# A change to a kernel

A Trainium2 kernel in raw Bass for eight cores. Each change is traced through the code before it is run; then its result is given, and at the end why.

## The inputs

The reference program's inputs, by name, type and shape, before any split over the cores:

~~~text
L0_attn_x: float32 [8, 2048, 1024]
L0_attn_time_decay: float32 [1024]
L0_attn_time_first: float32 [1024]
L0_attn_time_mix_k: float32 [1, 1, 1024]
L0_attn_time_mix_v: float32 [1, 1, 1024]
L0_attn_time_mix_r: float32 [1, 1, 1024]
L0_attn_W_k: float32 [1024, 1024]
L0_attn_W_v: float32 [1024, 1024]
L0_attn_W_r: float32 [1024, 1024]
L0_attn_W_o: float32 [1024, 1024]
L0_ffn_wqkv: float32 [2, 1024, 1536]
L0_ffn_q_scale: float32 [2, 64]
L0_ffn_k_scale: float32 [2, 64]
L0_ffn_wo: float32 [2, 512, 1024]
L0_ffn_ln_g: float32 [2, 1024]
L0_ffn_ln_b: float32 [2, 1024]
L0_ffn_w1: float32 [2, 1024, 5460]
L0_ffn_b1: float32 [2, 5460]
L0_ffn_w2: float32 [2, 2730, 1024]
L0_ffn_b2: float32 [2, 1024]
~~~

## The kernel

This version passes the check below. Parts that the changes do not touch are left out, as marked.

~~~python
import math
import numpy as np
from contextlib import ExitStack
import concourse.bass as bass
import concourse.mybir as mybir
from concourse.bass_utils import run_bass_kernel_spmd
F32 = mybir.dt.float32
BF16 = mybir.dt.bfloat16
AF = mybir.ActivationFunctionType
ALU = mybir.AluOpType
AX = mybir.AxisListType
T = 2048
D = 1024
CH = 8
NCORES = 8
HEADS = 8
DH = 64
INNER = 512
HID = 2730
NJ = 22
NSLOT = 44
WIN = 512
FT = 512
NF = T // FT
NT = T // 128
# ... lines 26 to 31 stand in the diff
    base = (2.0 * i + 0.4 * 64.0) / (1.4 * 64.0)
    t = np.arange(T, dtype=np.float64)
    ang = t[:, None] * inv_freq[None, :]
    power = (t - T // 2) / float(WIN // 2)
    scl = base[None, :] ** power[:, None]
    cos = np.cos(ang)
    sin = np.sin(ang)
    def mk(tabc, tabs):
        cs = np.concatenate([tabc, tabc], 1)
        sn = np.concatenate([-tabs, tabs], 1)
        return cs, sn
    csq, snq = mk(cos * scl * 8.0, sin * scl * 8.0)
    csk, snk = mk(cos / scl, sin / scl)
    rot = np.concatenate([csq, csk, snq, snk], 1)
    rot = np.ascontiguousarray(rot, np.float32)
    cbf = {}
    segsbf = []
    def addbf(name, arr):
        cbf[name] = np.asarray(arr, np.float32)
        segsbf.append(name)
    addbf("ident", np.eye(128, dtype=np.float32))
    a = np.arange(128)[:, None]
    j = np.arange(128)[None, :]
    addbf("maskA", np.where(j >= a, 0.0, NEG))
    addbf("maskB", np.where(j <= a, 0.0, NEG))
    resident = ["ident", "maskA", "maskB"]
    return cbf, segsbf, rot, resident
def _pack(cdict, order):
    offs = {}
    cols = 0
    for nm in order:
        a = cdict[nm].reshape(128, -1)
        offs[nm] = (cols, a.shape[1])
# ... lines 65 to 73 left out
        self.sem = sem
# ... lines 75 to 82 left out
    def at(self, *name):
        return self.table.get(name, 1) if self.dry else self.table[name]
# ... lines 85 to 91 left out
def build(nc):
    dt = lambda nm, shp, k=None: (nc.dram_tensor(nm, shp, F32, kind=k)
                                  if k else nc.dram_tensor(nm, shp, F32)).ap()
    x_h = dt("x", [T, D], "ExternalInput")
    out_h = dt("out", [T, D], "ExternalOutput")
# ... lines 97 to 102 left out
    wkT_h = dt("wkT", [D, D], "ExternalInput")
    wvT_h = dt("wvT", [D, D], "ExternalInput")
    wrT_h = dt("wrT", [D, D], "ExternalInput")
    woT_h = dt("woT", [D, D], "ExternalInput")
    wqkv_h = dt("wqkv", [2, D, 1536], "ExternalInput")
    wof_h = dt("wof", [2, INNER, D], "ExternalInput")
    w1i_h = dt("w1i", [2, D, NSLOT * 128], "ExternalInput")
    w2p_h = dt("w2p", [2, NJ * 128, D], "ExternalInput")
    x1_h = nc.dram_tensor("x1", [T, D], BF16).ap()
    ya_h = dt("ya", [T + 1, D])
    yb_h = dt("yb", [T + 1, D])
    b2r_h = dt("b2r", [2, D], "ExternalInput")
    es = ExitStack()
    with es:
        sem = lambda nm: es.enter_context(nc.semaphore(nm))
        pe_done, dve_done, act_done, pool_done = (
            Done(sem("pe_done")), Done(sem("dve_done")),
            Done(sem("act_done")), Done(sem("pool_done")))
        ENGINES = (pe_done, dve_done, act_done, pool_done)
        smw_in, cbf_in, zero_out = sem("smw_in"), sem("cbf_in"), sem("zero_out")
# ... lines 123 to 132 left out
        ya_out = [[sem(f"ya{l}{k}_out") for k in range(3)] for l in range(2)]
# ... lines 134 to 155 left out
        WK = fsb("WK", [128, CH, D], BF16)
        WV = fsb("WV", [128, CH, D], BF16)
        WR = fsb("WR", [128, CH, D], BF16)
        WO = fsb("WO", [128, CH, D], BF16)
        XA = fsb("XA", [128, 2, D], F32)
        XB = fsb("XB", [128, 2, D], F32)
        HT = fsb("HT", [128, 2, D], BF16)
        H = fsb("H", [128, 2, CH, FT + 2], BF16)
        DX = fsb("DX", [128, CH, FT], BF16)
        XK = fsb("XK", [128, CH, FT], BF16)
        XV = fsb("XV", [128, CH, FT], BF16)
        XR = fsb("XR", [128, CH, FT], BF16)
        WKVR = fsb("WKVR", [128, 2, CH, FT], BF16)
# ... lines 169 to 173 left out
        SG = fsb("SG", [128, 2, 2, FT], BF16)
        RG = fsb("RG", [128, 2, 2, FT], BF16)
        VT = fsb("VT", [128, 2, 2, FT], BF16)
        BB = fsb("BB", [128, 2, FT + 2], BF16)
        AA = fsb("AA", [128, 2, FT + 2], BF16)
        UN = fsb("UN", [128, 2, FT], BF16)
        QD = fsb("QD", [128, 2, FT], F32)
        RQ = fsb("RQ", [128, 2, FT], BF16)
        Z = fsb("Z", [128, 2, D], F32)
        X1T = fsb("X1T", [128, 2, D], BF16)
        CPP = fsb("CPP", [128, CH], F32)
        CBB = fsb("CBB", [128, CH], BF16)
        CAA = fsb("CAA", [128, CH], BF16)
        NU = fsb("NU", [128, CH], F32)
        TM = fsb("TM", [128, 3, CH], F32)
        BS1 = fsb("BS1", [128, 12], F32)
        BS2 = fsb("BS2", [128, 12], F32)
        MV1 = fsb("MV1", [128, NT, 4], F32)
        MV2 = fsb("MV2", [128, 2, 4], F32)
        MV3 = fsb("MV3", [128, 2, 4], F32)
        ZJ = fsb("ZJ", [128, D], BF16)
        PK = front.enter_context(nc.psum_tensor("pk", [128, 2048], F32))
        PR = front.enter_context(nc.psum_tensor("pr", [128, 1024], F32))
        PO = front.enter_context(nc.psum_tensor("po", [128, 1024], F32))
        front.close()
        class Attn:
            def __init__(self, l):
                pa = ExitStack()
                asb = lambda nm, shp, dty: pa.enter_context(
                    nc.sbuf_tensor(nm + f"_l{l}", shp, dty))
                self.WQKV = asb("WQKV", [128, CH, 1536], BF16)
                asb("W1HOLE", [128, 32768], BF16)
                self.WOF = asb("WOF", [128, 4, D], BF16)
# ... lines 207 to 229 stand in the diff
                pa.close()
            def bank(self, b):
                return self.PS[:, 512 * b:512 * b + 512]
            def slot(self, hp):
                return 1536 if hp == 3 else 0
            def score(self, hp):
                return self.PS[:, self.slot(hp):self.slot(hp) + 1280]
            def spare(self, hp):
                o = self.slot(hp) + 1280
                return self.PS[:, o:o + 256].bitcast(BF16)
            def qkv(self, n, i):
                return self.bank(i if n == 0 else 3 + i)
            def wo(self, half):
                return self.bank(3 + half)
            def hqt(self, n):
                return self.bank((2, 5, 7)[n]).bitcast(BF16)
            def qkt(self):
                return self.bank(5).bitcast(BF16)
            def ptr(self):
                return self.bank(6).bitcast(BF16)
            def o(self):
                return self.bank(7)
        class Ffn:
            def __init__(self, l):
                pb = ExitStack()
                bsb = lambda nm, shp, dty: pb.enter_context(
                    nc.sbuf_tensor(nm + f"_l{l}", shp, dty))
                self.W1G = [None] * 6
                for g in (4, 5, 0, 1, 2, 3):
                    self.W1G[g] = bsb(f"W1G{g}", [128, CH, 1024 if g < 5 else 512], BF16)
                self.W2P = bsb("W2P", [128, NJ, 1024], BF16)
                self.HACT = bsb("HACT", [128, NJ, FT], BF16)
                self.HB = bsb("HB", [128, CH, FT], BF16)
                self.ZN = bsb("ZN", [128, 4, D], BF16)
                self.YL = bsb("YL", [128, 2, D], F32)
                self.YS = bsb("YS", [128, 3, D], F32)
                self.B2 = bsb("B2B", [128, D], F32)
                self.GE = bsb("GE", [128, 2, FT], BF16)
                self.X1 = bsb("X1T", [128, 2, D], BF16)
# ... lines 269 to 275 left out
                self.TP = [ps(f"tp{i}", 1024, BF16) for i in range(2)]
                pb.close()
        A, F = [], []
        for l in range(2):
            A.append(Attn(l))
            F.append(Ffn(l))
# ... lines 282 to 307 left out
        def tr_pe(pe, t):
# ... lines 309 to 312 left out
            for c in range(CH):
# ... lines 314 to 316 left out
        def gemm_pe(pe, dst, W, X, oc, *name):
            for kc in range(CH):
                i = pe.matmul(dst, W[:, kc, oc * 128:oc * 128 + 128], X[:, kc, :],
                              start=(kc == 0), stop=(kc == CH - 1))
            i.then_inc(pe_done.sem, pe_done.tick(*name))
        def out_pe(pe, g):
# ... lines 323 to 326 left out
            elif g == 13:
# ... lines 328 to 330 left out
            for half in range(2):
                for kc in range(CH):
                    i = pe.matmul(po(g)[:, 512 * half:512 * half + 512],
                                  WKVR[:, bb % 2, kc, tc * 128:tc * 128 + 128],
                                  WO[:, kc, 512 * half:512 * half + 512],
                                  start=(kc == 0), stop=(kc == CH - 1))
# ... lines 337 to 379 left out
        def hq_pe(pe, l, n):
            R = A[l]
            pe.wait_ge(yt_in[l][n % 4], 32 * (n // 4 + 1))
            for c in range(CH):
                i = pe.transpose(R.hqt(n)[:, c * 128:c * 128 + 128],
                                 R.YT[:, n % 4, c * 128:c * 128 + 128], cbf("ident"))
            i.then_inc(pe_done.sem, pe_done.tick("ht", l, n))
        def hq_half(pe, l, n, half):
            R = A[l]
            pe.wait_ge(yt_in[l][n % 4], 32 * (n // 4 + 1))
            qk_tr(pe, R.spare(1 + half), R.YT[:, n % 4, 512 * half:512 * half + 512])
        def qkv_pe(pe, l, n, w):
            R = A[l]
            if w == 0:
                pe.wait_ge(dve_done.sem, dve_done.at("hq", l, n, 1))
                if n == 2:
                    pe.wait_ge(dve_done.sem, dve_done.at("t2", l, 1, 1))
                    pe.wait_ge(act_done.sem, act_done.at("sq", l, 1, 0))
                elif n > 2:
                    pe.wait_ge(act_done.sem, act_done.at("ex", l, n - 3, 3, 1))
            for kc in range(CH):
                i = pe.matmul(R.qkv(n, w), R.HQ[:, n % 2, kc, :],
                              R.WQKV[:, kc, 512 * w:512 * w + 512],
                              start=(kc == 0), stop=(kc == CH - 1))
# ... lines 404 to 409 left out
        def score_pe(pe, l, n, hp):
            R = A[l]
            S = R.score(hp)
            ch = window(n)
            if hp == 0:
                pe.wait_ge(act_done.sem, act_done.at("kr", l, n))
                pe.wait_ge(act_done.sem, act_done.at("qz", l, n))
                if n:
                    pe.wait_ge(act_done.sem, act_done.at("ex", l, n - 1, 2, 1))
                    if n + 2 < NT:
                        pe.wait_ge(dve_done.sem, dve_done.at("hq", l, n + 2, 1))
                else:
                    pe.wait_ge(dve_done.sem, dve_done.at("t2", l, 0, 1))
                    pe.wait_ge(act_done.sem, act_done.at("sq", l, 0, 0))
                    pe.wait_ge(pool_done.sem, pool_done.at("qz", l, 1))
            elif hp == 1:
                pe.wait_ge(act_done.sem, act_done.at("ex", l, n, 0, 1))
                if n + 3 < NT:
                    hq_half(pe, l, n + 3, 0)
            elif hp == 2:
                pe.wait_ge(act_done.sem, act_done.at("ex", l, n, 1, 1))
# ... lines 431 to 433 left out
            else:
                if n:
                    pe.wait_ge(dve_done.sem, dve_done.at("ya", l, n - 1, 1))
                if n + 1 < NT:
                    pe.wait_ge(act_done.sem, act_done.at("kr", l, n + 1))
                if n == 0:
                    pe.wait_ge(dve_done.sem, dve_done.at("t2", l, 2, 1))
# ... lines 441 to 459 left out
        def ptr_pe(pe, l, n, hp, h):
            R = A[l]
            nk = len(window(n))
            u = 4 * n + hp
            pe.wait_ge(act_done.sem, act_done.at("ex", l, n, hp, h))
            if h:
                pe.wait_ge(act_done.sem, act_done.at("pt", l, n, hp, 0))
            elif u:
                pe.wait_ge(dve_done.sem, dve_done.at("pt", l, (u - 1) // 4, (u - 1) % 4, 1))
                if hp == 1 and n:
                    pe.wait_ge(act_done.sem, act_done.at("of", l, n - 1))
# ... lines 471 to 474 left out
            i.then_inc(pe_done.sem, pe_done.tick("tp", l, n, hp, h))
        def pv_pe(pe, l, n, hp):
            R = A[l]
# ... lines 478 to 480 left out
                    pe.wait_ge(dve_done.sem, dve_done.at("on", l, n - 1))
# ... lines 482 to 495 left out
        def ot_pe(pe, l, n):
            R = A[l]
            pe.wait_ge(dve_done.sem, dve_done.at("on", l, n))
# ... lines 499 to 502 left out
        def qkt_pe(pe, l, n):
            R = A[l]
            if n + 1 < NT:
                pe.wait_ge(act_done.sem, act_done.at("vr", l, n + 1))
            else:
                pe.wait_ge(act_done.sem, act_done.at("ex", l, n - 2, 3, 1))
            pe.wait_ge(pool_done.sem, pool_done.at("qn", l, n))
            qk_tr(pe, R.qkt()[:, 0:512], R.QKB[:, n % 2, 0:512])
            qk_tr(pe, R.qkt()[:, 512:1024], R.QKB[:, n % 2, 512:1024]
                  ).then_inc(pe_done.sem, pe_done.tick("qkt", l, n))
        def wo_pe(pe, l, n, half):
            R = A[l]
            if half == 0:
                pe.wait_ge(act_done.sem, act_done.at("of", l, n))
                if n + 3 < NT:
                    pe.wait_ge(dve_done.sem, dve_done.at("t2", l, n + 3, 1))
                    pe.wait_ge(act_done.sem, act_done.at("sq", l, n + 3, 0))
                else:
                    pe.wait_ge(act_done.sem, act_done.at("ex", l, n if n + 1 == NT else n, 3, 1))
# ... lines 522 to 526 left out
        def attn_pe(pe, l):
            R = A[l]
            for n in range(3):
                if l == 0:
                    if n == 0:
                        pe.wait_ge(dve_done.sem, dve_done.at("dd", NPS - 1))
                    elif n == 1:
# ... lines 534 to 542 left out
            qk_tr(pe, R.ptr()[:, 0:512], R.QKB[:, 0, 0:512])
            qk_tr(pe, R.ptr()[:, 512:1024], R.QKB[:, 0, 512:1024]
                  ).then_inc(pe_done.sem, pe_done.tick("qkt", l, 0))
            score_pe(pe, l, 0, 0)
            for n in range(NT):
                ahead = n + 2 < NT
                if ahead:
                    qkv_pe(pe, l, n + 2, 0)
                if n:
                    pv_pe(pe, l, n - 1, 3)
                ptr_pe(pe, l, n, 0, 0)
                ptr_pe(pe, l, n, 0, 1)
                score_pe(pe, l, n, 1)
                if ahead:
                    qkv_pe(pe, l, n + 2, 1)
                if n:
                    ot_pe(pe, l, n - 1)
                if ahead:
                    qkv_pe(pe, l, n + 2, 2)
                pv_pe(pe, l, n, 0)
                ptr_pe(pe, l, n, 1, 0)
                if n:
                    wo_pe(pe, l, n - 1, 0)
                if n + 1 < NT:
                    qkt_pe(pe, l, n + 1)
                score_pe(pe, l, n, 2)
                ptr_pe(pe, l, n, 1, 1)
                if n:
                    wo_pe(pe, l, n - 1, 1)
                score_pe(pe, l, n, 3)
                ptr_pe(pe, l, n, 2, 0)
                pv_pe(pe, l, n, 1)
                ptr_pe(pe, l, n, 2, 1)
                if n + 1 < NT:
# ... lines 577 to 609 stand in the diff
                        pe.wait_ge(dve_done.sem,
                                   dve_done.at("hact", l, fb, j - 2) if j >= 2
                                   else dve_done.at("hact", l, fb - 1, NJ - 2 + j))
                    for bank, s_ in ((R.BG[jp], 2 * j + 1), (R.BA[jp], 2 * j)):
                        for kc in range(CH):
                            i = pe.matmul(bank[:],
                                          R.W1G[j // 4][:, kc, s_ % 8 * 128:
                                                        s_ % 8 * 128 + 128],
                                          R.HB[:, kc, :], start=(kc == 0),
                                          stop=(kc == CH - 1))
                        i.then_inc(pe_done.sem,
                                   pe_done.tick("w1g" if s_ % 2 else "w1a", l, fb, j))
                if fb == 0:
                    pe.wait_ge(w2_in[l], 96)
                for tc in range(4):
                    for half in range(2):
                        first = tc == 0 and half == 0
                        if first:
                            pe.wait_ge(dve_done.sem, dve_done.at("hact", l, fb, NJ - 3))
                            if fb:
                                pe.wait_ge(dve_done.sem, dve_done.at("ys", l, fb - 1, 3, 0))
                        elif fb or tc:
                            pe.wait_ge(dve_done.sem,
                                       dve_done.at("ys", l, fb, tc - 1, half) if tc
                                       else dve_done.at("ys", l, fb - 1, 3, 1))
                        for j in range(NJ):
                            if first and j >= NJ - 2:
                                pe.wait_ge(dve_done.sem, dve_done.at("hact", l, fb, j))
                            i = pe.matmul(R.BY[half][:],
                                          R.HACT[:, j, tc * 128:tc * 128 + 128],
                                          R.W2P[:, j, half * 512:half * 512 + 512],
                                          start=(j == 0), stop=(j == NJ - 1))
                        i.then_inc(pe_done.sem, pe_done.tick("w2", l, fb, tc, half))
                    if tc < 2 and fb + 1 < NF:
                        zt_pe(pe, l, fb + 1, tc)
# ... lines 645 to 664 left out
        def z_v(v, g):
# ... lines 666 to 670 left out
            else:
                v.wait_ge(zero_out, 32)
# ... lines 673 to 818 left out
        def hq_v(v, l, n):
            R = A[l]
# ... lines 821 to 823 left out
            v.tensor_copy(R.HQ[:, n % 2, :, :],
                          R.hqt(n).rearrange("p (c n) -> p c n", c=8)
                          ).then_inc(dve_done.sem, dve_done.tick("hq", l, n, 1))
        def hqh_v(v, l, n, half):
            R = A[l]
            v.wait_ge(pe_done.sem, pe_done.at("s", l, n - 3, 1 + half))
            v.tensor_copy(R.HQ[:, n % 2, 4 * half:4 * half + 4, :],
                          R.spare(1 + half).rearrange("p (c n) -> p c n", c=4)
                          ).then_inc(dve_done.sem, dve_done.tick("hq", l, n, half))
        def rope_v(v, l, n, w):
            R = A[l]
            p = n % 2
            qk = R.qkv(n, w).rearrange("p (h d) -> p h d", h=8)
            t1 = R.T1[:, p, 512 * w:512 * w + 512].rearrange("p (h d) -> p h d", h=8)
            t2 = R.T2[:, p, 512 * w:512 * w + 512].rearrange("p (h d) -> p h d", h=8)
            rt = R.RT[:, n // 4 % 2, n % 4, :].rearrange("p (s w d) -> p s w d", s=2, w=2)
# ... lines 840 to 845 left out
            v.tensor_tensor(t1, qk, rt[:, 0, w].unsqueeze(1).to_broadcast([128, 8, 64]),
                            ALU.mult).then_inc(dve_done.sem, dve_done.tick())
            v.tensor_tensor(t2[:, :, 0:32], qk[:, :, 32:64],
                            rt[:, 1, w, 0:32].unsqueeze(1).to_broadcast([128, 8, 32]),
                            ALU.mult).then_inc(dve_done.sem, dve_done.tick())
            v.tensor_tensor(t2[:, :, 32:64], qk[:, :, 0:32],
                            rt[:, 1, w, 32:64].unsqueeze(1).to_broadcast([128, 8, 32]),
                            ALU.mult).then_inc(dve_done.sem, dve_done.tick("t2", l, n, w))
        def ss_v(v, l, n):
            R = A[l]
# ... lines 856 to 858 left out
            v.reduce_sum(R.SS[:, n % 2, :], R.SQ[:].rearrange("p (h d) -> p h d", h=16),
# ... lines 860 to 863 left out
        def max_v(v, l, n, hp):
            R = A[l]
# ... lines 866 to 868 left out
            if u >= 2:
                v.wait_ge(act_done.sem, act_done.at("ex", l, (u - 2) // 4, (u - 2) % 4, 1))
# ... lines 871 to 875 left out
        def pt_v(v, l, n, hp):
            R = A[l]
            nk = 128 * len(window(n))
            u = 4 * n + hp
            v.wait_ge(pe_done.sem, pe_done.at("tp", l, n, hp, 1))
# ... lines 881 to 884 left out
        def on_v(v, l, n):
            R = A[l]
            v.wait_ge(act_done.sem, act_done.at("ex", l, n, 3, 1))
            if n >= 2:
                v.wait_ge(dve_done.sem, dve_done.at("on", l, n - 2))
            v.reciprocal(R.RC[:, n % 2, :], R.SM[:, n % 2, :]
                         ).then_inc(dve_done.sem, dve_done.tick("rc", l, n))
            v.wait_ge(pe_done.sem, pe_done.at("pv", l, n, 3))
            v.wait_ge(dve_done.sem, dve_done.at("rc", l, n))
            v.tensor_tensor(R.OTK[:, n % 2, :].rearrange("p (h d) -> p h d", h=8),
                            R.o().rearrange("p (h d) -> p h d", h=8),
                            R.RC[:, n % 2, :].unsqueeze(2).to_broadcast([128, 8, 64]),
                            ALU.mult
                            ).then_inc(dve_done.sem, dve_done.tick("on", l, n))
        def ya_v(v, l, n, half):
            R = A[l]
            if half == 0:
                v.wait_ge(yr_in[l][n % 3], 16 * (n // 3 + 1))
            v.wait_ge(pe_done.sem, pe_done.at("wo", l, n, half))
            yr = R.YR[:, n % 3, half * 512:half * 512 + 512]
            v.tensor_tensor(yr, yr, R.wo(half), ALU.add
                            ).then_inc(dve_done.sem, dve_done.tick("ya", l, n, half))
        def attn_v(v, l):
            for n in range(3):
                hq_v(v, l, n)
                if n < 2:
                    rope_v(v, l, n, 0)
                    rope_v(v, l, n, 1)
                    ss_v(v, l, n)
            max_v(v, l, 0, 0)
            for n in range(NT):
                ahead = n + 2 < NT
                if n:
                    on_v(v, l, n - 1)
                pt_v(v, l, n, 0)
                if ahead:
                    rope_v(v, l, n + 2, 0)
                max_v(v, l, n, 1)
                if n + 3 < NT:
# ... lines 924 to 929 stand in the diff
                if n + 3 < NT:
                    hqh_v(v, l, n + 3, 1)
                pt_v(v, l, n, 1)
                if n:
                    ya_v(v, l, n - 1, 1)
                max_v(v, l, n, 3)
# ... lines 936 to 945 stand in the diff
            for h in range(2):
                v.wait_ge(dve_done.sem, dve_done.n)
                v.bn_stats(R.BS[:, k, 6 * h:6 * h + 6], src[:, 512 * h:512 * h + 512]
                           ).then_inc(dve_done.sem, dve_done.tick())
            v.wait_ge(dve_done.sem, dve_done.n)
            v.bn_aggr(R.MV[:, k, 0:2], R.BS[:, k, :]
                      ).then_inc(dve_done.sem, dve_done.tick(*name))
        def zs_v(v, l, fb, p):
            R = F[l]
            for k in range(2):
                v.wait_ge(yl_in[l][k], 32 * (2 * fb + p + 1))
                lnstat_v(v, R, R.YL[:, k, :], k, "zv", l, fb, 2 * p + k)
        def zn_v(v, l, fb, p):
            R = F[l]
            v.wait_ge(act_done.sem, act_done.at("zr", l, fb, p))
            if fb:
                v.wait_ge(pe_done.sem, pe_done.at("zt", l, fb - 1, p, 1))
            for k in range(2):
                v.wait_ge(dve_done.sem, dve_done.n)
                v.tensor_scalar(R.ZN[:, 2 * p + k, :], R.YL[:, k, :],
                                R.MV[:, k, 0:1], R.MV[:, k, 2:3],
                                ALU.subtract, ALU.mult
                                ).then_inc(dve_done.sem,
                                           dve_done.tick("zn", l, fb, 2 * p + k))
        def hb_v(v, l, fb, p):
            R = F[l]
            for half in range(2):
                v.wait_ge(pe_done.sem, pe_done.at("zt", l, fb, p, half))
                for cc in range(4):
# ... lines 975 to 992 stand in the diff
                    v.wait_ge(pe_done.sem, pe_done.at("w1a", l, fb, j))
                    v.wait_ge(act_done.sem, act_done.at("gelu", l, fb, j))
                    v.wait_ge(dve_done.sem, dve_done.n)
                    v.scalar_tensor_tensor(R.HACT[:, j, :], R.BA[jp][:],
                                           smw(f"b1i{l}")[:, 2 * j:2 * j + 1],
                                           R.GE[:, jp, :], ALU.add, ALU.mult
                                           ).then_inc(dve_done.sem,
                                                      dve_done.tick("hact", l, fb, j))
                    if fb + 1 < NF and j in (7, 15):
                        zs_v(v, l, fb + 1, j // 8)
                    if fb + 1 < NF and j in (9, 17):
                        zn_v(v, l, fb + 1, j // 8 - 1)
                for tc in range(4):
                    n = 4 * fb + tc
                    for half in range(2):
                        v.wait_ge(pe_done.sem, pe_done.at("w2", l, fb, tc, half))
                        v.wait_ge(pool_done.sem, pool_done.at("yb2", l, n))
                        v.wait_ge(dve_done.sem, dve_done.n)
                        ys = R.YS[:, n % 3, half * 512:half * 512 + 512]
                        v.tensor_tensor(ys, ys, R.BY[half][:], ALU.add
                                        ).then_inc(dve_done.sem,
                                                   dve_done.tick("ys", l, fb, tc, half))
                    if l == 1:
                        lnstat_v(v, R, R.YS[:, n % 3, :], 2 + n % 2, "fv", n)
                    if tc < 2 and fb + 1 < NF:
                        hb_v(v, l, fb + 1, tc)
                    if l == 1:
                        v.wait_ge(act_done.sem, act_done.at("fr", n))
                        v.wait_ge(dve_done.sem, dve_done.n)
                        v.tensor_scalar(R.YS[:, n % 3, :], R.YS[:, n % 3, :],
                                        R.MV[:, 2 + n % 2, 0:1],
                                        R.MV[:, 2 + n % 2, 2:3],
                                        ALU.subtract, ALU.mult
# ... lines 1026 to 1042 left out
        def ht_s(s, t):
# ... lines 1044 to 1048 left out
            s.activation(H[:, b % 2, :, 2 + tc * 128:2 + tc * 128 + 128],
                         rot(rot_t(t)).bitcast(BF16).rearrange("p (c n) -> p c n", c=CH),
                         AF.Copy).then_inc(act_done.sem, act_done.tick("ht", t))
        def sc_s(s, m, b):
# ... lines 1053 to 1055 left out
            for c in range(CH):
# ... lines 1057 to 1099 left out
        def y0_s(s, g):
# ... lines 1101 to 1108 left out
            s.activation(MV3[:, g % 2, 2:3], MV3[:, g % 2, 1:2], AF.Ln,
                         scale=1.0 / D, bias=smw("eps")
# ... lines 1111 to 1159 left out
        def sq_s(s, l, n, w):
            R = A[l]
# ... lines 1162 to 1164 left out
            s.activation(R.SQ[:, 512 * w:512 * w + 512], R.qkv(n, w), AF.Square
                         ).then_inc(act_done.sem, act_done.tick("sq", l, n, w))
        def vr_s2(s, l, n):
            R = A[l]
# ... lines 1169 to 1171 left out
        def rn_s(s, l, n):
            R = A[l]
# ... lines 1174 to 1181 left out
        def qk_src(l, n, o):
            src = (A[l].qkt() if n else A[l].ptr())[:, o:o + 512]
            return src.rearrange("p (c n) -> p c n", c=4)
        def qz_s(s, l, n):
            R = A[l]
# ... lines 1187 to 1191 left out
        def kr_s(s, l, n):
            R = A[l]
# ... lines 1194 to 1196 left out
        def ex_s(s, l, n, hp, h):
            R = A[l]
# ... lines 1199 to 1201 left out
            if h == 0:
                s.wait_ge(dve_done.sem, dve_done.at("nb", l, n, hp))
                if u >= 2:
                    s.wait_ge(pe_done.sem, pe_done.at("tp", l, (u - 2) // 4, (u - 2) % 4, 1))
# ... lines 1206 to 1209 left out
            s.activation(R.PRB[:, u % 2, h, 0:nk], S[:, 640 * h:640 * h + nk],
                         AF.Exp, bias=R.MX[:, u % 2, h:h + 1],
                         accum_out=R.SM[:, n % 2, 2 * hp + h:2 * hp + h + 1]
                         ).then_inc(act_done.sem, act_done.tick("ex", l, n, hp, h))
        def pt_s(s, l, n, hp):
            R = A[l]
            nk = 128 * len(window(n))
            u = 4 * n + hp
            s.wait_ge(pe_done.sem, pe_done.at("tp", l, n, hp, 0))
# ... lines 1219 to 1222 left out
        def of_s(s, l, n):
            R = A[l]
            s.wait_ge(pe_done.sem, pe_done.at("ot", l, n))
            if n >= 2:
                s.wait_ge(pe_done.sem, pe_done.at("wo", l, n - 2, 1))
            s.activation(R.OF[:, n % 2, :, :],
                         R.ptr()[:, 0:512].rearrange("p (c n) -> p c n", c=4), AF.Copy
                         ).then_inc(act_done.sem, act_done.tick("of", l, n))
        def attn_s(s, l):
            for n in range(2):
                sq_s(s, l, n, 0)
                sq_s(s, l, n, 1)
                vr_s2(s, l, n)
                rn_s(s, l, n)
            qz_s(s, l, 0)
            kr_s(s, l, 0)
            for n in range(NT):
                ahead = n + 2 < NT
                ex_s(s, l, n, 0, 0)
                ex_s(s, l, n, 0, 1)
                pt_s(s, l, n, 0)
                if ahead:
                    sq_s(s, l, n + 2, 0)
                    sq_s(s, l, n + 2, 1)
                if n:
                    of_s(s, l, n - 1)
                ex_s(s, l, n, 1, 0)
                if ahead:
                    vr_s2(s, l, n + 2)
                ex_s(s, l, n, 1, 1)
                pt_s(s, l, n, 1)
                if n + 1 < NT:
                    qz_s(s, l, n + 1)
# ... lines 1256 to 1261 stand in the diff
                if ahead:
                    rn_s(s, l, n + 2)
                pt_s(s, l, n, 3)
            of_s(s, l, NT - 1)
        def rstd_s(s, R, k, w, ready, *name):
            s.wait_ge(dve_done.sem, ready)
            s.wait_ge(act_done.sem, act_done.n)
            s.activation(R.MV[:, k:k + w, 2:3], R.MV[:, k:k + w, 1:2], AF.Ln,
                         bias=smw("eps")).then_inc(act_done.sem, act_done.tick())
            s.wait_ge(act_done.sem, act_done.n)
            s.activation(R.MV[:, k:k + w, 2:3], R.MV[:, k:k + w, 2:3], AF.Exp,
# ... lines 1273 to 1280 stand in the diff
                    s.wait_ge(pe_done.sem, pe_done.at("w1g", l, fb, j))
                    if fb or j >= 2:
                        s.wait_ge(dve_done.sem,
                                  dve_done.at("hact", l, fb, j - 2) if j >= 2
                                  else dve_done.at("hact", l, fb - 1, NJ - 2 + j))
                    s.wait_ge(act_done.sem, act_done.n)
                    s.activation(R.GE[:, jp, :], R.BG[jp][:], AF.Gelu,
                                 bias=smw(f"b1i{l}")[:, 2 * j + 1:2 * j + 2]
                                 ).then_inc(act_done.sem,
                                            act_done.tick("gelu", l, fb, j))
                    if fb + 1 < NF and j in (7, 15):
                        p = j // 8
                        rstd_s(s, R, 0, 2, dve_done.at("zv", l, fb + 1, 2 * p + 1),
                               "zr", l, fb + 1, p)
                for tc in range(4 if l == 1 else 0):
                    n = 4 * fb + tc
                    rstd_s(s, R, 2 + n % 2, 1, dve_done.at("fv", n), "fr", n)
        def negmean_g(g, MV, ready, *name):
            g.wait_ge(act_done.sem, ready)
            g.tensor_scalar(MV[:, 3:4], MV[:, 0:1], MV[:, 2:3], -1.0, ALU.mult, ALU.mult
                            ).then_inc(pool_done.sem, pool_done.tick(*name))
        def nz_g(g, q):
            g.wait_ge(dve_done.sem, dve_done.at("m1", q))
            g.wait_ge(pool_done.sem, pool_done.at("n2", q))
            if q >= 2:
                g.wait_ge(act_done.sem, act_done.at("y0", q - 2))
            g.tensor_tensor(MV3[:, q % 2, 0:1], MV2[:, q % 2, 3:4], MV1[:, q, 0:1],
                            ALU.subtract
                            ).then_inc(pool_done.sem, pool_done.tick("nz", q))
        def n3_g(g, q):
            g.wait_ge(act_done.sem, act_done.at("r3", q))
            g.tensor_tensor(MV3[:, q % 2, 3:4], MV3[:, q % 2, 0:1], MV3[:, q % 2, 2:3],
                            ALU.mult
# ... lines 1314 to 1344 left out
        def front_g(g):
# ... lines 1346 to 1363 left out
            for ps in range(NPS + 6):
# ... lines 1365 to 1383 left out
                elif ps == NPS:
# ... lines 1385 to 1387 left out
                elif ps == NPS + 1:
# ... lines 1389 to 1392 left out
                elif ps <= NPS + 3:
# ... lines 1394 to 1399 left out
        def wof_g(g, l):
            g.dma_start(out=A[l].WOF[:], in_=wof_h[l].rearrange("(kc p) o -> p kc o", p=128)
                        ).then_inc(wa_in[l], 16)
        def wa_g(g, l):
            g.dma_start(out=A[l].WQKV[:], in_=wqkv_h[l].rearrange("(c p) o -> p c o", p=128)
# ... lines 1405 to 1407 left out
        def yt_g(g, l, n):
            R = A[l]
            r0 = n * 128
            if l == 0:
# ... lines 1412 to 1414 left out
                else:
                    g.wait_ge(zero_out, 32)
# ... lines 1417 to 1419 left out
            g.dma_start(out=R.YT[:, n % 4, 0:512], in_=ya_h[r0 + 1:r0 + 129, 0:512]
                        ).then_inc(yt_in[l][n % 4], 16)
            g.dma_start(out=R.YT[:, n % 4, 512:1024], in_=ya_h[r0:r0 + 128, 512:1024]
                        ).then_inc(yt_in[l][n % 4], 16)
        def rt_g(g, l, fb):
            R = A[l]
# ... lines 1426 to 1428 left out
            rt = R.RT[:, fb % 2, :, :]
            g.tensor_tensor(rt, rt, R.QKS[:].unsqueeze(1).to_broadcast([128, 4, 256]),
                            ALU.mult
                            ).then_inc(pool_done.sem, pool_done.tick("rt", l, fb))
        def qkb_g(g, l, n):
            R = A[l]
            p = n % 2
            for w in range(2):
                ws = slice(512 * w, 512 * w + 512)
                g.wait_ge(dve_done.sem, dve_done.at("t2", l, n, w))
                g.tensor_tensor(R.T1[:, p, ws], R.T1[:, p, ws], R.T2[:, p, ws], ALU.add
                                ).then_inc(pool_done.sem, pool_done.tick("ka", l, n, w))
        def qkn_g(g, l, n):
            R = A[l]
# ... lines 1443 to 1447 left out
            g.tensor_tensor(R.QKB[:, p, :].rearrange("p (h d) -> p h d", h=16),
                            R.T1[:, p, :].rearrange("p (h d) -> p h d", h=16),
# ... lines 1450 to 1452 left out
        def attn_g(g, l):
            R = A[l]
# ... lines 1455 to 1486 left out
        def w1_g(g, l, i):
            je = min(4 * i + 4, NJ)
            g.dma_start(out=F[l].W1G[i][:],
# ... lines 1490 to 1492 left out
        def yb2_g(g, l, n):
            R = F[l]
# ... lines 1495 to 1497 left out
        def fo_g(g, m):
            R = F[1]
# ... lines 1500 to 1504 left out
        def ffn_g(g, l):
            R = F[l]
# ... lines 1507 to 1535 left out
        def front_y(y):
# ... lines 1537 to 1540 left out
            y.dma_start(out=ya_h[0:1, :], in_=Z[0:1, 1, :]).then_inc(zero_out, 16)
            y.dma_start(out=yb_h[0:1, :], in_=Z[0:1, 1, :]).then_inc(zero_out, 16)
# ... lines 1543 to 1556 left out
                                in_=Z[:, g % 2, :]).then_inc(y0_out[g % 2], 16)
                if ps == NPS + 1:
                    y.wait_ge(dve_done.sem, dve_done.at("wk", NPS - 1))
                    y.wait_ge(act_done.sem, act_done.at("rq", NPS - 1))
                    tables_y(y, 0)
        def yr_y(y, l, n):
            if l == 0:
                y.wait_ge(y0_out[n % 2], 16 * (n // 2 + 1))
            if n >= 3:
                y.wait_ge(ya_out[l][n % 3], 16 * (n // 3))
            y.dma_start(out=A[l].YR[:, n % 3, :],
                        in_=ya_h[1 + n * 128:1 + n * 128 + 128, :]
                        ).then_inc(yr_in[l][n % 3], 16)
        def rt_y(y, l, fb):
            if fb >= 2:
                y.wait_ge(dve_done.sem, dve_done.at("t2", l, 4 * fb - 5, 1))
            y.dma_start(out=A[l].RT[:, fb % 2, :, :],
                        in_=rot_h[fb * FT:fb * FT + FT, :]
                        .rearrange("(t p) c -> p t c", p=128)
                        ).then_inc(rot_in[l][fb % 2], 16)
        def tables_y(y, l):
            y.dma_start(out=A[l].QKS[:], in_=qks_h[l:l + 1, :].to_broadcast([128, 256])
                        ).then_inc(qks_in[l], 16)
            rt_y(y, l, 0)
            rt_y(y, l, 1)
        def attn_y(y, l):
            R = A[l]
            if l:
                y.wait_ge(pe_done.sem, pe_done.at("w2", 0, NF - 1, 3, 1))
                wait_stores(y, yf_out[0], 4 * NF)
                tables_y(y, 1)
            for n in range(3):
                yr_y(y, l, n)
# ... lines 1590 to 1606 stand in the diff
                y.dma_start(out=R.YL[:, tc % 2, 0:512],
                            in_=yb_h[1 + r0:1 + r0 + 128, 0:512]
                            ).then_inc(yl_in[l][tc % 2], 16)
                y.dma_start(out=R.YL[:, tc % 2, 512:1024],
                            in_=yb_h[r0:r0 + 128, 512:1024]
                            ).then_inc(yl_in[l][tc % 2], 16)
        def ys_y(y, l, n):
            R = F[l]
            if n >= 3:
                y.wait_ge(yf_out[l][n % 3], 16 * (n // 3))
            y.dma_start(out=R.YS[:, n % 3, :], in_=yb_h[1 + n * 128:1 + n * 128 + 128, :]
                        ).then_inc(ys_in[l][n % 3], 16)
            if l == 1:
                if n >= 2:
                    y.wait_ge(pool_done.sem, pool_done.at("fo", n - 2))
                y.dma_start(out=R.X1[:, n % 2, :], in_=x1_h[n * 128:n * 128 + 128, :]
                            ).then_inc(x1_in[n % 2], 16)
        def ffn_y(y, l):
            R = F[l]
            y.wait_ge(pe_done.sem, pe_done.at("wo", l, NT - 1, 1))
# ... lines 1627 to 1633 stand in the diff
                if fb + 1 < NF:
                    yl_y(y, l, fb + 1)
                for tc in range(4):
                    n = 4 * fb + tc
                    if n + 2 < 4 * NF:
                        ys_y(y, l, n + 2)
                    if l == 0:
                        y.wait_ge(dve_done.sem, dve_done.at("ys", l, fb, tc, 1))
                        y.dma_start(out=ya_h[1 + n * 128:1 + n * 128 + 128, :],
                                    in_=R.YS[:, n % 3, :]
                                    ).then_inc(yf_out[l][n % 3], 16)
                    else:
                        y.wait_ge(pool_done.sem, pool_done.at("fo", n))
                        y.dma_start(out=out_h[n * 128:n * 128 + 128, :],
                                    in_=R.YS[:, n % 3, :]
                                    ).then_inc(yf_out[l][n % 3], 16)
            if l == 1:
                wait_stores(y, yf_out[1], 4 * NF)
        def tensor_program(pe):
            rwkv_pe(pe)
            for l in range(2):
                attn_pe(pe, l)
                ffn_pe(pe, l)
        def vector_program(v):
            rwkv_v(v)
            for l in range(2):
                attn_v(v, l)
                ffn_v(v, l)
        def scalar_program(s):
            rwkv_s(s)
            for l in range(2):
                attn_s(s, l)
                ffn_s(s, l)
# ... lines 1667 to 1726 left out
def _prep_weights(inp):
# ... lines 1728 to 1739 left out
    w1i = np.zeros((2, D, NSLOT, 128), np.float32)
# ... lines 1741 to 1744 left out
    d["w1i"] = w1i.reshape(2, D, NSLOT * 128)
    w2 = inp["L0_ffn_w2"]
    w2p = np.zeros((2, NJ * 128, D), np.float32)
# ... lines 1748 to 1769 left out
~~~

## The check

Each version is built for the chip and then run in the instruction-level simulator with its race detector on. The run must end, and the outputs must be finite and agree with the reference within bounds. A version can fail by a data race, a semaphore race, a deadlock, NaN or inf, wrong values, a read of memory that it has not written, or a refusal by the build. The simulator fills memory that was never written with NaN and refuses most reads of bytes that still belong to an earlier tile.

## Change 1, to the kernel above

~~~diff
--- before.py
+++ after.py
@@ -26,6 +26,7 @@
 NPS = 4 * NF
 NEG = -1.0e30
 RING = 8
+YRGAP = 128
 def _host_consts():
     i = np.arange(32, dtype=np.float64)
     inv_freq = 1.0 / (10000.0 ** (2.0 * i / 64.0))
@@ -207,23 +208,24 @@
                 self.KR = asb("KR", [128, 4, RING, 128], BF16)
                 self.VR = asb("VR", [128, RING, 512], BF16)
                 self.QZ = asb("QZ", [128, 2, 4, 3, 128], BF16)
-                self.T1 = asb("T1", [128, 2, 1024], F32)
-                self.T2 = asb("T2", [128, 2, 1024], F32)
-                self.SQ = asb("SQ", [128, 1024], F32)
-                self.QKB = asb("QKB", [128, 2, 1024], BF16)
                 self.PRB = asb("PRB", [128, 2, 2, 640], BF16)
                 self.PTB = asb("PTB", [128, 2, 2, 640], BF16)
                 self.OTK = asb("OTK", [128, 2, 512], BF16)
                 self.OF = asb("OF", [128, 2, 4, 128], BF16)
-                self.YT = asb("YT", [128, 4, D], BF16)
-                self.HQ = asb("HQ", [128, 2, CH, 128], BF16)
-                self.RT = asb("RT", [128, 2, 4, 256], F32)
-                self.QKS = asb("QKS", [128, 256], F32)
                 self.SS = asb("SS", [128, 2, 16], F32)
                 self.RN = asb("RN", [128, 4, 16], F32)
                 self.MX = asb("MX", [128, 2, 2], F32)
                 self.SM = asb("SM", [128, 2, 8], F32)
                 self.RC = asb("RC", [128, 2, 8], F32)
+                self.T1 = asb("T1", [128, 2, 1024], F32)
+                self.T2 = asb("T2", [128, 2, 1024], F32)
+                self.SQ = asb("SQ", [128, 1024], F32)
+                self.QKB = asb("QKB", [128, 2, 1024], BF16)
+                self.YT = asb("YT", [128, 4, D], BF16)
+                self.HQ = asb("HQ", [128, 2, CH, 128], BF16)
+                self.RT = asb("RT", [128, 2, 4, 256], F32)
+                self.QKS = asb("QKS", [128, 256], F32)
+                asb("YRGAP", [128, YRGAP], F32)
                 self.YR = asb("YR", [128, 3, D], F32)
                 self.PS = pa.enter_context(
                     nc.psum_tensor(f"psa_l{l}", [128, 4096], F32))
@@ -577,33 +579,44 @@
                     score_pe(pe, l, n + 1, 0)
                 ptr_pe(pe, l, n, 3, 0)
                 pv_pe(pe, l, n, 2)
+                if n + 1 == NT:
+                    zt_pe(pe, l, 0, 0)
                 ptr_pe(pe, l, n, 3, 1)
             pv_pe(pe, l, NT - 1, 3)
+            zt_pe(pe, l, 0, 1)
             ot_pe(pe, l, NT - 1)
             wo_pe(pe, l, NT - 1, 0)
             wo_pe(pe, l, NT - 1, 1)
+        def tp(l, fb, p, half):
+            if fb:
+                return F[l].TP[half][:]
+            return A[l].bank((0, 1, 2, 5)[2 * p + half]).bitcast(BF16)
         def zt_pe(pe, l, fb, p):
             R = F[l]
             pe.wait_ge(dve_done.sem, dve_done.at("zn", l, fb, 2 * p + 1))
             for half in range(2):
-                if fb or p:
+                if fb == 0:
+                    pe.wait_ge(act_done.sem,
+                               act_done.at("ex", l, NT - 1, 3 if p and half else 2, 1))
+                elif fb > 1 or p:
                     pe.wait_ge(dve_done.sem,
                                dve_done.at("hb", l, fb if p else fb - 1, 1 - p, half))
                 for tt in range(2):
                     for cc in range(4):
                         c = half * 4 + cc
                         i = pe.transpose(
-                            R.TP[half][:, cc * 256 + tt * 128:cc * 256 + tt * 128 + 128],
+                            tp(l, fb, p, half)[:, cc * 256 + tt * 128:
+                                               cc * 256 + tt * 128 + 128],
                             R.ZN[:, 2 * p + tt, c * 128:c * 128 + 128], cbf("ident"))
                 i.then_inc(pe_done.sem, pe_done.tick("zt", l, fb, p, half))
         def ffn_pe(pe, l):
             R = F[l]
-            zt_pe(pe, l, 0, 0)
-            zt_pe(pe, l, 0, 1)
             for fb in range(NF):
                 pe.wait_ge(dve_done.sem, dve_done.at("hb", l, fb, 1, 1))
                 for j in range(NJ):
                     jp = j % 2
+                    if fb == 0 and j == 1:
+                        pe.wait_ge(dve_done.sem, dve_done.at("ya", l, NT - 1, 1))
                     if fb == 0 and j % 4 == 0:
                         pe.wait_ge(w1_in[l][j // 4], 16)
                     if fb or j >= 2:
@@ -924,6 +937,8 @@
                     hqh_v(v, l, n + 3, 0)
                 if ahead:
                     rope_v(v, l, n + 2, 1)
+                else:
+                    zs_v(v, l, 0, n + 2 - NT)
                 if n:
                     ya_v(v, l, n - 1, 0)
                 max_v(v, l, n, 2)
@@ -936,10 +951,15 @@
                 pt_v(v, l, n, 2)
                 if ahead:
                     ss_v(v, l, n + 2)
+                if not ahead:
+                    zn_v(v, l, 0, n + 2 - NT)
                 if n + 1 < NT:
                     max_v(v, l, n + 1, 0)
+                else:
+                    hb_v(v, l, 0, 0)
                 pt_v(v, l, n, 3)
             on_v(v, l, NT - 1)
+            hb_v(v, l, 0, 1)
             ya_v(v, l, NT - 1, 0)
             ya_v(v, l, NT - 1, 1)
         def lnstat_v(v, R, src, k, *name):
@@ -975,18 +995,13 @@
                     c = half * 4 + cc
                     v.wait_ge(dve_done.sem, dve_done.n)
                     v.tensor_scalar(R.HB[:, c, p * 256:p * 256 + 256],
-                                    R.TP[half][:, cc * 256:cc * 256 + 256],
+                                    tp(l, fb, p, half)[:, cc * 256:cc * 256 + 256],
                                     smw(f"lng{l}")[:, c:c + 1],
                                     smw(f"lnb{l}")[:, c:c + 1], ALU.mult, ALU.add
                                     ).then_inc(dve_done.sem,
                                                dve_done.tick("hb", l, fb, p, half))
         def ffn_v(v, l):
             R = F[l]
-            for p in range(2):
-                zs_v(v, l, 0, p)
-                zn_v(v, l, 0, p)
-            hb_v(v, l, 0, 0)
-            hb_v(v, l, 0, 1)
             for fb in range(NF):
                 for j in range(NJ):
                     jp = j % 2
@@ -1256,6 +1271,10 @@
                     kr_s(s, l, n + 1)
                 ex_s(s, l, n, 2, 0)
                 ex_s(s, l, n, 2, 1)
+                if not ahead:
+                    p = n + 2 - NT
+                    rstd_s(s, F[l], 0, 2, dve_done.at("zv", l, 0, 2 * p + 1),
+                           "zr", l, 0, p)
                 pt_s(s, l, n, 2)
                 ex_s(s, l, n, 3, 0)
                 ex_s(s, l, n, 3, 1)
@@ -1273,8 +1292,6 @@
                          scale=-0.5).then_inc(act_done.sem, act_done.tick(*name))
         def ffn_s(s, l):
             R = F[l]
-            for p in range(2):
-                rstd_s(s, R, 0, 2, dve_done.at("zv", l, 0, 2 * p + 1), "zr", l, 0, p)
             for fb in range(NF):
                 for j in range(NJ):
                     jp = j % 2
@@ -1590,17 +1607,26 @@
             for n in range(NT):
                 if n % 4 == 3 and n // 4 + 2 < NF:
                     rt_y(y, l, n // 4 + 2)
+                if n == NT - 3:
+                    yl_y(y, l, 0, 0, 2)
+                elif n == NT - 2:
+                    yl_y(y, l, 0, 2, 4)
                 y.wait_ge(dve_done.sem, dve_done.at("ya", l, n, 1))
                 y.dma_start(out=yb_h[1 + n * 128:1 + n * 128 + 128, :],
                             in_=R.YR[:, n % 3, :]
                             ).then_inc(ya_out[l][n % 3], 16)
                 if n + 3 < NT:
                     yr_y(y, l, n + 3)
-        def yl_y(y, l, fb):
+        def yl_y(y, l, fb, t0=0, t1=4):
             R = F[l]
-            for tc in range(4):
+            for tc in range(t0, t1):
                 n = 4 * fb + tc
                 r0 = n * 128
+                if n == 0:
+                    y.wait_ge(zero_out, 32)
+                    y.wait_ge(dve_done.sem, dve_done.at("t2", l, NT - 1, 1))
+                if fb == 0:
+                    y.wait_ge(ya_out[l][n % 3], 16 * (n // 3 + 1))
                 if n >= 2:
                     y.wait_ge(dve_done.sem, dve_done.at(
                         "zn", l, fb if tc >= 2 else fb - 1, (tc - 2) % 4))
@@ -1627,7 +1653,6 @@
             wait_stores(y, ya_out[l], 4 * NF)
             y.dma_start(out=R.B2[:], in_=b2r_h[l:l + 1, :].to_broadcast([128, D])
                         ).then_inc(b2_in[l], 16)
-            yl_y(y, l, 0)
             ys_y(y, l, 0)
             ys_y(y, l, 1)
             for fb in range(NF):
~~~

### Trace

1. The hunks, in order.
 - Constant `YRGAP = 128`.
 - Attn SBUF order: T1, T2, SQ, QKB, YT, HQ, RT, QKS move behind RC; a 512-byte gap precedes YR.
 - PE: `zt_pe(l,0,0)` and `zt_pe(l,0,1)` move into attention's tail. They write PS banks 0, 1, 2, 5 through the new `tp`; a `ya` wait is added at j == 1.
 - Vector: `zs_v`, `zn_v`, `hb_v` of fb 0 move to n = 14, 15 and after the loop.
 - Scalar: the two fb 0 `rstd_s` calls move to n = 14, 15.
 - Sync: `yl_y` takes a range and runs at n = 13 and 14, with waits on `zero_out`, `t2` and `ya_out`.

2. New Attn offsets, in bytes per partition:
 - WQKV 0, W1HOLE 24576, WOF 90112, KR 98304, VR 106496, QZ 114688.
 - PRB 120832, PTB 125952, OTK 131072, OF 133120 to 135168.
 - SS to RC, to 135696. T1 135696, T2 143888, SQ 152080, QKB 156176, YT 160272, HQ 168464.
 - RT 172560, QKS 180752, gap 181776, YR 182288 to 194576.

 Ffn: W1G 0 to 90112, W2P to 135168, HACT to 157696, HB to 165888, ZN to 174080, YL to 182272, YS to 194560, B2 to 198656. So YL meets only RT, QKS and the gap, and stops 16 bytes below YR. Padding of the small tensors only moves YR up. Attn still ends below Ffn, so the peak does not grow through it.

3. Does the early YL load overwrite a live RT or QKS? It waits `dve_done.at("t2", l, NT - 1, 1)`, the last rope read. QKS is read by the Pool multiply that prepares RT, upstream of the rope. Tile 1 follows tile 0 on the same sync program. Closed.

4. Are the yb rows present? Tile 0 reads rows 0 to 128: `zero_out` 32 covers row 0, and `ya_out[l][0]` >= 16 covers store 0. Tile 1 waits `ya_out[1]` >= 16, tile 2 `ya_out[2]` >= 16, tile 3 `ya_out[0]` >= 32. The shifted row belongs to the previous tile, already waited for. Can a later store fill the count? The Trainium skill's DMA page warns of two in-flight DMAs on one semaphore. Here `yr_y(n + 3)` waits for store n on that semaphore before store n + 3 is issued, so these thresholds were passed earlier by the same engine.

5. YL slot reuse: tile 2 waits `zn(l,0,0)`, tile 3 `zn(l,0,1)`. `zs_v` p = 0 wants `yl_in` 32 and p = 1 wants 64; each tile adds 32 to its slot's semaphore. The counts agree.

6. Can the sync program and Vector block each other? Sync at n = 13 issues tiles 0, 1 after `t2(15,1)`, which Vector reaches at n = 13 before `ya(12)`. Vector at n = 14 runs `zs_v` p 0, then `ya(13)`, then `zn_v` p 0. Its `zr` comes from Scalar after `ex(14,2,1)`. Sync at n = 14 has passed `ya(13,1)`, waits `zn`, and issues tiles 2, 3. Vector at n = 15 takes them before `ya(14,0)`. No cycle.

7. The n = 15 tail. PE: `ptr(3,0)`, `pv(2)`, `zt` p 0, `ptr(3,1)`, `pv(3)`, `zt` p 1, `ot`, `wo`. Vector: `pt_v(2)`, `zn` p 1, `hb` p 0, `pt_v(3)`, `on`, `hb` p 1, `ya`. `zt` p 0 wants `zn(0,1)` from n = 14 and `ex(15,2,1)`. `hb` p 0 wants only that `zt`. `zt` p 1 wants `zn(0,3)`, issued before `hb` p 0, and `ex(15,3,1)`. Scalar's p 1 `rstd_s` wants `zv(0,3)`, early in Vector's n = 15. `on` wants `pv(3)`, `ot` wants `on`, and `hb` p 1 wants a `zt` that stands before `ot`. All acyclic.

8. PSUM: scores hp 0 to 2 use columns 0 to 1280, banks 0, 1 and half of 2; hp 3 uses 1536 to 2816, banks 3, 4 and half of 5. Banks 0, 1, 2 are free after `ex(15,2,1)` and bank 5 after `ex(15,3,1)`, which are exactly the waits. `spare` is used only for n + 3 < 16. The bitcast bank is 1024 BF16 columns, and the largest index 3*256 + 128 + 128 is 1024. Every transpose pair is an aligned word, and nothing accumulates. `hb_v` reads the same `tp`.

9. Hand-over to FFN banks: fb 0 waits `hb(0,1,1)`, which frees 0, 1, 2, 5. Wo's banks 3, 4 are released by the j == 1 wait on `ya(15,1)`. The order of BG, BA, BY is left out, so bank use at j = 0 is not shown. Banks 6 and 7 were read by `of(15)` and `on(15)`, both waited for by PE. For fb 1, TP has no earlier user, hence `fb > 1 or p`; p = 1 waits `hb(1,0)`, and fb 2 waits `hb(1,1)`.

10. ZN and HB over Attn data. ZN covers YT's tail, HQ and the first 1520 bytes of RT. `zn` p 0 follows `zr`, after `ex(14,2,1)`, hence after PE score (14,2); the qkv matmuls of tiles 14 and 15 ended in n = 12 and 13. Matmuls complete in order by the Trainium skill's TensorE page. RT's readers are earlier on Vector and had their `t2` ticks. HB covers QKB's tail and YT; the `qkt(15)` transposes precede `zt`, for which HB waits. Closed.

11. MV reuse: `zs_v` p 1 starts with waits on `dve_done.n`, past both p 0 `zn` reads. `rstd_s` p 1 waits `zv(0,3)`, later still. BS and MV come in left-out lines, beside or after X1.

12. Does W2P now cover buffers that live longer? Formerly bytes 120832 to 135168 were T1 and most of T2; now they are PRB, PTB, OTK and OF, read until `wo(15)`. The waits on the w2 loads are left out and unchanged. W2P's head already lies over WOF, read by `wo(15,1)`, and over VR, read by `pv(15,3)`. A wait on the last wo before all chunks would cover it, while chunk-wise early release would not. The printed lines do not decide.

13. HACT over SS to RC and T1 is written after w1 and `dve_done.n`, past `on(15)`. B2's first 16 bytes overlap YR, but its load follows `wait_stores`. Front overlap: RT, QKS and YT shift by 528 bytes and YR by 512; the buffers beneath partly stand in left-out lines, and the table loads keep their waits on `wk` and `rq`.

14. Forecast: no printed line breaks. The riskiest new access that closes is YL over RT, held by the `t2` wait. The residual risk is the unseen w2 loads over PRB, PTB, OTK and OF, and the front overlap; either would appear as a data race. A pass is likelier.

Verdict before the run: it passes the check (chance of passing: 69 in 100).

### Result

The version passed the check.

## Why change 1 passed

A near version failed with a data race:

~~~text
RaceCondition: Single-core race (core 0)
WRITE(YL_l0) without proper synchronization with prior op WRITE(YR_l0) that updates yr00_in to 96, but this WRITE only waited on yr00_in >= 80. Both are SDMA packets (numbered per (queue, engine) ring, over the whole run, in the order their producers registered them): prior is packets on HWDGE queue of SP (qSPDynamicHW) engines 0,1,2,3,4,5,6,7,8,9,10,11,12,13,14,15 (#100 on engine 0); current is packets on HWDGE queue of SP (qSPDynamicHW) engines 0,1,2,3,4,5,6,7,8,9,10,11,12,13,14,15 (#104 on engine 0): same ring (engine 0), but no packet from #100 up to (not including) #104 carries DMB or WB, [cut]
[cut]
~~~

From that version to this one:

~~~diff
--- before.py
+++ after.py
@@ -27,5 +27,5 @@
 NEG = -1.0e30
 RING = 8
-YRGAP = 96
+YRGAP = 128
 def _host_consts():
     i = np.arange(32, dtype=np.float64)
@@ -616,4 +616,6 @@
                 for j in range(NJ):
                     jp = j % 2
+                    if fb == 0 and j == 1:
+                        pe.wait_ge(dve_done.sem, dve_done.at("ya", l, NT - 1, 1))
                     if fb == 0 and j % 4 == 0:
                         pe.wait_ge(w1_in[l][j // 4], 16)
~~~

The case turns on byte placement. `YL` ends at 182272: 90112 for `W1G`, plus 45056, 22528, 8192, 8192 and 8192. `YR` starts at 181776 plus the gap (any padding of the small tensors only moves it up). With `YRGAP = 128` the gap is 512 bytes, so `YR` starts at 182288 before any padding, at least 16 bytes clear.

With 96 the gap is 384 bytes and `YR` starts at 182160 before any padding. The last bytes of `YL` slot 1 then lie on the head of `YR` slot 0. The sync program issues `yr_y(y, l, 15)` at n = 12 and `yl_y(y, l, 0, 0, 2)` at n = 13; tile 1 goes to slot 1.

The message fits. Slot 0 is loaded for n = 0, 3, 6, 9, 12 and 15, so 96 is tile 15's load. The sync program has seen only 80, which `ya` of tile 12 carries. The second write is likely tile 1's columns 512:1024: the message names buffers and packets, not columns, but in slot 1 only that half reaches `YR`.

Sharing a ring does not order a write after an earlier write: the message finds no DMB or WB packet between the two, and the Trainium skill's DMA page says that when a later descriptor on one queue completes, an earlier one is guaranteed to have finished reading but not writing. Here the gap, not a wait, keeps the two apart. The other hunk, a PE wait on `ya` in the FFN, orders neither of these sync loads.

The trace in hindsight. The forecast was right. Step 2 decided it: `YL` "stops 16 bytes below YR", which recounts as 182288 − 182272. Step 14 names `YL` over `RT` as the riskiest access, while the near version broke at the `YR` edge.

Step 7 is false in "`hb` p 0 wants only that `zt`": `hb_v` also has `v.wait_ge(dve_done.sem, dve_done.n)`. That waits on Vector's own earlier ticks, so no cycle appears.

Steps 9, 11, 12 and 13 rested partly on left-out lines: the FFN bank order, `BS` and `MV`, the w2 loads, and the front buffers. The pass settles those doubts for the simulator, not for the chip.

To carry over. When a DMA load is moved ahead of the wait that closed an earlier phase, add up in bytes where its buffer ends against every buffer that phase still loads, because sharing one queue does not order the two writes.
